# A change to a kernel

A Trainium2 kernel in raw Bass. Each change is traced through the code before it is run; then its result is given, and at the end why.

## The inputs

The reference program's inputs, by name, type and shape:

~~~text
x: float32 [8, 128, 256]
ctx_512: float32 [8, 128, 64]
g_xattn: float32 [2]
g_ffn: float32 [2]
L0_ffn_w_gate_up: float32 [1408, 256]
L0_ffn_w_down: float32 [256, 704]
L1_xattn_Wq: float32 [2048, 256]
L1_xattn_w_kc_q: float32 [16, 128, 192]
L1_xattn_w_kc_kv: float32 [16, 128, 64]
L1_xattn_W_qr: float32 [16, 192, 64]
L1_xattn_W_kr: float32 [16, 64, 64]
L1_xattn_Wo: float32 [256, 2048]
L1_ffn_w_up_q: int32 [1024, 256]
L1_ffn_w_up_scale: float32 [1024, 4]
L1_ffn_b_up: float32 [1024]
L1_ffn_w_up_lora_a: float32 [256, 16]
L1_ffn_w_up_lora_b: float32 [16, 1024]
L1_ffn_w_down_q: int32 [256, 1024]
L1_ffn_w_down_scale: float32 [256, 16]
L1_ffn_b_down: float32 [256]
L1_ffn_w_down_lora_a: float32 [1024, 16]
L1_ffn_w_down_lora_b: float32 [16, 256]
~~~

## The kernel

This version passes the check below. Parts that the changes do not touch are left out, as marked.

~~~python
from contextlib import ExitStack
import concourse.bass as bass
import numpy as np
from concourse import mybir
ACT = mybir.ActivationFunctionType
ALU = mybir.AluOpType
X = mybir.AxisListType.X
F32 = mybir.dt.float32
BF16 = mybir.dt.bfloat16
I32 = mybir.dt.int32
P = 128
NB, S, D = 8, 128, 256
DC = D // P
CTX = 64
LN_EPS = 1e-5
HD, KV, G = 8, 8, 4
KP = KV // 2
HQ = KV * G
SC0 = float(1.0 / np.sqrt(np.float32(HD)))
NSLOT = 6
KROWS = NSLOT * HD
MROWS = KROWS + 3
FI = 704
FO = 2 * FI
OC = FO // P
IC = (FI + P - 1) // P
ILAST = FI - (IC - 1) * P
QMAX = 127.0
MAGIC = 1.5 * 2.0 ** 23
QEPS = 1e-8
H1, DCQ, R = 16, 192, 64
HP = H1 // 2
QT = 4
PT2 = HP // QT
CW = 3 * P
SWAPS = ((0, 0, 32, 0, 96), (0, 32, 64, 1, 0), (0, 96, 32, 0, 0), (1, 0, 64, 0, 32),
         (2, 64, 64, 3, 32), (3, 0, 32, 3, 96), (3, 32, 64, 2, 64), (3, 96, 32, 3, 0))
FH = 1024
HC = FH // P
LR = 16
BLK = 64
def stacked_ffn_attention_kernel(nc, x, ctx_kv, g_xattn, g_ffn, w1, w2, wq, kcq, kckv, wqr_t, wkr_t, wo_t,
                                 upq_t, ups_t, b_up, up_a_t, up_b, dnq_t, dns_t, b_dn, dn_a_t, dn_b,
                                 ident_in, cosq, sinq, cosk, sink, out):
    with ExitStack() as stack:
        def sb(name, shape, dt=F32):
            return stack.enter_context(nc.sbuf_tensor(name, shape, dt))
        def psum(name):
            return stack.enter_context(nc.psum_tensor(name, [P, 1024], F32))
        def sem(name):
            return stack.enter_context(nc.semaphore(name))
        PA = [psum("PA0"), psum("PA1")]
        PB = [psum("PB0"), psum("PB1")]
# ... lines 54 to 70 left out
        WC = sb("WC", [P, DC, HP * CW])
        M = sb("M", [P, 2, HP, 4, 64])
        N2 = sb("N2", [P, HP, D])
        WU = sb("WU", [P, DC, FH])
        WD = sb("WD", [P, HC, D])
# ... lines 76 to 78 left out
        def take(words):
            used[0] += words
            return arena[:, used[0] - words:used[0]]
        area1 = take(9216)
        QC = [area1[:, i * 768:(i + 1) * 768] for i in (0, 1)]
        QS = [area1[:, i * 768:(i + 1) * 768] for i in (2, 3)]
# ... lines 85 to 95 left out
        PT = area0[:, 0:4096].rearrange("p (k c) -> p k c", k=KP)
        OT = area0[:, 4096:5120].rearrange("p (k c) -> p k c", k=2)
# ... lines 98 to 104 left out
        def share():
            late[0] += D
            return fold[0][:, late[0] - D:late[0]]
# ... lines 108 to 143 left out
        KR = sb("KR", [P, 2 * CTX])
# ... lines 145 to 153 left out
        def many(name, n):
            return [sem(f"{name}{i}") for i in range(n)]
# ... lines 156 to 172 left out
        pv0_full, ot_ready, oT_full = sem("pv0_full"), sem("ot_ready"), sem("oT_full")
# ... lines 174 to 191 left out
        def schedule(eng, before, step, after):
            before()
            step(0, True, False)
            with eng.Fori(1, NB - 1) as i:
                step(i, True, True)
            step(NB - 1, False, True)
            after()
        def schedule_q(eng, before, step, after):
            before()
            step(0, True, False, True)
            with eng.Fori(1, NB - 2) as i:
                step(i, True, True, True)
            step(NB - 2, True, True, False)
            step(NB - 1, False, True, False)
            after()
        def value(eng, n):
            return n if isinstance(n, int) else eng.snap(n)
        def wait(eng, s, n):
            if not (isinstance(n, int) and n <= 0):
                eng.wait_ge(s, n)
        def heads_in(hg):
            a = fold[hg // 2][:, (hg % 2) * 1792:(hg % 2 + 1) * 1792]
            return (a[:, 0:1024].rearrange("p (h d) -> p h d", h=4), a[:, 1024:1792].rearrange("p (h q) -> p h q", h=4))
        wqrT, wkrT = fold[0][0:64, 0:HP * CW], fold[0][0:64, HP * CW:HP * CW + H1 * R]
        def out_in(c):
            a = area1[:, 4096 + c * 2560:4096 + (c + 1) * 2560]
            return (a[:, 0:2048].rearrange("p (h d) -> p h d", h=8), a[:, 2048:2560].rearrange("p (h d) -> p h d", h=8))
        upq, ups = fold[1][:, 0:2048].bitcast(I32), fold[1][:, 2048:4096]
        dnq, dns = fold[0][:, 0:2048].bitcast(I32), fold[0][:, 2048:4096]
        def pairs(tile):
            return tile[:, 0:PT2 * CW].rearrange("p (a c) -> p a c", a=PT2)
# ... lines 223 to 225 left out
            def batch(dram, n):
                return (dram[n] if isinstance(n, int) else dram[bass.ds(n, 1)].rearrange("b s d -> (b s) d"))
            def load(dst, dram, n, s, *used):
                for u in used:
                    wait(sp, u, value(sp, n))
                sp.dma_start(dst[:], batch(dram, n)).then_inc(s, 16)
            def maxima0(n):
                wait(sp, mT0_ready, value(sp, n + 1))
                for e in range(2):
                    sp.dma_start(Qst[64 * e + KROWS:64 * e + MROWS, :, :], mT0[48 * e:48 * e + 48, :]).then_inc(l_mrow0, 16)
            def store(n):
                wait(sp, y_ready, value(sp, n + 2))
                sp.dma_start(batch(out, n), yo).then_inc(stored, 16)
            def load_heads(hg):
                a, b = heads_in(hg)
                sp.dma_start(a, wq[hg * 512:(hg + 1) * 512, :].rearrange("(h k) d -> k h d", k=P)).then_inc(l_heads[hg], 16)
                sp.dma_start(b, kcq[hg * 4:(hg + 1) * 4].rearrange("h k q -> k h q")).then_inc(l_heads[hg], 16)
            def folded(n):
                sp.wait_ge(fold_full[0], n)
                sp.wait_ge(fold_full[1], n)
# ... lines 246 to 293 left out
            def step(i, a, f, q):
                if a:
                    load(xr, x, i + 1, l_xr, x1_ready)
                    load(ctx1, ctx_kv, i + 1, l_ctx1, kr_ready)
                if q:
                    load(x0, x, i + 2, l_x0, sq_ready)
                if a:
                    maxima0(i + 1)
                if q:
                    load(ctx0, ctx_kv, i + 2, l_ctx0, v_ready, sk_ready)
                if f:
                    store(i - 1)
# ... lines 306 to 317 left out
            def power(n, v):
                wait(pool, ln_ve[n], v)
                nc.gpsimd.tensor_tensor(rv[n][:, 1:2], rv[n][:, 0:1], neghalf[:], ALU.pow).then_inc(ln_pow[n], 1)
# ... lines 321 to 325 left out
            def keys0(n):
                t, v = value(pool, n), value(pool, n + 1)
                wait(pool, l_ctx0, value(pool, 16 * n + 16))
                wait(pool, kT_full, t)
                nc.gpsimd.tensor_tensor(slots[:, :, :, 0, :], cv.unsqueeze(2).broadcast_to(twice), one2, ALU.mult).then_inc(k_part[0], 1)
                nc.gpsimd.tensor_tensor(slots[:, :, 1, 2, :], cv, one, ALU.mult)
                wait(pool, k_part[0], v)
                nc.gpsimd.tensor_tensor(rk1[:], cv, slots[:, :, 0, 0, :], ALU.subtract).then_inc(k_part[1], 1)
                wait(pool, k_part[1], v)
                nc.gpsimd.tensor_tensor(slots[:, :, :, 1, :], rk1[:].unsqueeze(2).broadcast_to(twice), one2, ALU.mult).then_inc(k_part[2], 1)
                wait(pool, k_part[2], v)
                nc.gpsimd.tensor_tensor(rk2[:], rk1[:], slots[:, :, 0, 1, :], ALU.subtract).then_inc(k_part[3], 1)
                wait(pool, k_part[3], v)
                nc.gpsimd.tensor_tensor(slots[:, :, 0, 2, :], rk2[:], one, ALU.mult).then_inc(sk_ready, 1)
            def values0(n):
                wait(pool, pv0_full, value(pool, n))
                nc.gpsimd.tensor_tensor(Vaug[:, :, 0:HD], cv, one, ALU.mult).then_inc(v_ready, 1)
            def probs1(v, e):
                wait(pool, rs1_ready[e], v)
                p = P1[:, e, :].rearrange("p (h s) -> p h s", s=P)
                nc.gpsimd.tensor_tensor(p, p, rs1[:, e * HP:(e + 1) * HP].unsqueeze(2).broadcast_to([P, HP, P]),
                                        ALU.mult).then_inc(p1_ready[e], 1)
            def keys1(n):
                v = value(pool, n + 1)
                wait(pool, l_ctx1, value(pool, 16 * n + 16))
                nc.gpsimd.tensor_tensor(kt1[:], ctx1[:], ck[:], ALU.mult).then_inc(kr_part[0], 1)
                nc.gpsimd.tensor_tensor(kt2[:, 0:32], ctx1[:, 32:64], sk[:, 0:32], ALU.mult)
                nc.gpsimd.tensor_tensor(kt2[:, 32:64], ctx1[:, 0:32], sk[:, 32:64], ALU.mult).then_inc(kr_part[1], 1)
                wait(pool, kr_part[0], v)
                wait(pool, kr_part[1], v)
                wait(pool, cxT_full[1], value(pool, n))
                nc.gpsimd.tensor_tensor(KR[:, 0:2 * CTX].rearrange("p (a c) -> p a c", a=2),
                                        kt1[:].unsqueeze(1).broadcast_to([P, 2, CTX]),
                                        kt2[:].unsqueeze(1).broadcast_to([P, 2, CTX]), ALU.add).then_inc(kr_ready, 1)
            def biases():
                n = FH + D
                row, ones3 = b3[0:3, :], onesf[0:3, 0:1].broadcast_to([3, n])
                def one_row(r):
                    return ident[0:3, r:r + 1].broadcast_to([3, n])
                steps = [0]
                def link(ins):
                    steps[0] += 1
                    ins.then_inc(bias_link, 1)
                    pool.wait_ge(bias_link, steps[0])
                pool.wait_ge(l_small, 16 * 6)
                link(nc.gpsimd.tensor_tensor(bs, b_in, ones3, ALU.mult))
                link(nc.gpsimd.tensor_tensor(row, bs, one_row(0), ALU.mult))
                for r in (1, 2):
                    link(nc.gpsimd.tensor_tensor(b_in, b_in, bs, ALU.subtract))
                    link(nc.gpsimd.tensor_tensor(bs, b_in, ones3, ALU.mult))
                    link(nc.gpsimd.tensor_tensor(b_part[:], bs, one_row(r), ALU.mult))
                    link(nc.gpsimd.tensor_tensor(row, row, b_part[:], ALU.add))
            def before():
                pool.wait_ge(pool_setup, 8)
                power(0, 1)
                keys0(0)
                values0(0)
                nc.gpsimd.memset(b3[:], 0.0).then_inc(pool_setup, 1)
                nc.gpsimd.memset(M[:], 0.0).then_inc(pool_setup, 1)
                pool.wait_ge(l_ident, 16)
                pool.wait_ge(l_const, 16 * 4)
                pool.wait_ge(pool_setup, 10)
                power(0, 2)
                keys0(1)
                biases()
                values0(1)
                power(1, 1)
            def step(i, a, f, q):
                u, v, w, x = value(pool, i), value(pool, i + 1), value(pool, i + 2), value(pool, i + 3)
                keys1(i)
                if f:
                    power(3, u)
                power(2, v)
                if q:
                    power(0, x)
                    keys0(i + 2)
                    values0(i + 2)
                probs1(v, 0)
                if a:
                    power(1, w)
                probs1(v, 1)
            schedule_q(pool, before, step, lambda: power(3, NB))
        @block.scalar
        def _(act):
            def gates():
                act.wait_ge(l_const, 16 * 4)
                nc.scalar.activation(tx[:], gx[:], ACT.Tanh).then_inc(gates_ready, 1)
                nc.scalar.activation(tf[:], gf[:], ACT.Tanh).then_inc(gates_ready, 1)
                act.wait_ge(gates_ready, 2)
            def fold_heads(hg):
                for c in range(DC):
                    act.wait_ge(fold_full[c], hg + 1)
                    nc.scalar.copy(WC[:, c, hg * 768:(hg + 1) * 768].rearrange("p (h q) -> p h q", h=4),
                                   PB[c][:].rearrange("p (h q) -> p h q", h=4)[:, :, 0:DCQ]).then_inc(fold_taken[c], 1)
            def scales0():
                act.wait_ge(w1q_ready, 1)
                act.wait_ge(w2q_ready, 1)
                for k in range(OC + 2):
                    sc = w1c[:, 1, k:k + 1] if k < OC else w2c[:, 1, k - OC:k - OC + 1]
                    nc.scalar.activation(diag[:, k, :], ident[:], ACT.Copy, scale=sc).then_inc(diag_ready, 1)
            def weights0():
                for c in range(DC):
                    act.wait_ge(ffn0_full, 1 + c)
                    nc.scalar.copy(W1T[:, c, :], PAb[c][:, 0:FO]).then_inc(ffn0_taken, 1)
                act.wait_ge(ffn0_full, 3)
                nc.scalar.copy(W2T[:, 0:IC - 1, :], PAb[0][:, 0:(IC - 1) * D].rearrange("p (c d) -> p c d", d=D))
                nc.scalar.copy(W2T[0:ILAST, IC - 1, :], PAb[0][0:ILAST, (IC - 1) * D:IC * D]).then_inc(ffn0_taken, 1)
                act.wait_ge(ffn0_full, 4)
                nc.scalar.copy(w1s_b[:, 0:1024], PA[1][:]).then_inc(ffn0_taken, 1)
                act.wait_ge(ffn0_full, 5)
                nc.scalar.copy(w1s_b[:, 1024:FO], PA[0][:, 0:FO - 1024]).then_inc(ffn0_taken, 1)
                act.wait_ge(ffn0_full, 6)
                nc.scalar.activation(w2s_b[:], PA[1][:, 0:D], ACT.Copy, scale=tf[:, 0:1]).then_inc(ffn0_taken, 1)
            def fold_rope():
                act.wait_ge(pool_setup, 10)
                act.wait_ge(fold_full[0], 5)
                src = PB[0][:].rearrange("p (a k c) -> p a k c", a=4, k=4)
                dst = M[:, 0, 0:4, :, :]
                nc.scalar.copy(dst[:, :, 0, :], src[:, :, 0, :])
                nc.scalar.copy(dst[:, :, 3, :], src[:, :, 3, :])
                nc.scalar.copy(dst[0:64, :, 1, :], src[0:64, :, 1, :])
                nc.scalar.copy(dst[64:128, :, 2, :], src[64:128, :, 2, :]).then_inc(fold_taken[0], 1)
            def fold_out(c):
                act.wait_ge(fold_full[c], 6)
                nc.scalar.copy(N2[:, 4 * c:4 * c + 4, :], PB[c][:].rearrange("p (a d) -> p a d", a=4)).then_inc(fold_taken[c], 1)
            def keys0(v):
                wait(act, kT_full, v)
                nc.scalar.copy(Kst[:], PAb[1][:, 1024:1024 + KP * P].rearrange("p (b s) -> p b s", s=P)).then_inc(kst_ready, 1)
            def queries0(v):
                wait(act, qT_full, v)
                nc.scalar.copy(Qst, PAb[0][:, 0:2048].rearrange("p (b s) -> p b s", s=P)).then_inc(qst_ready, 1)
            def maxima0(v):
                wait(act, mT0_full, v)
                nc.scalar.copy(mT0[:], PAb[0][0:3 * HQ, 0:P]).then_inc(mT0_ready, 1)
            def exp0(v, kp):
                wait(act, s0T_full[kp], v)
                nc.scalar.activation(PT[:, kp, :], PA[(kp + 1) % 2][:], ACT.Exp, scale=SC0).then_inc(exp0_done[kp], 1)
            def outputs0(v):
                wait(act, pv0_full, v)
                nc.scalar.copy(OT, PA[1][:].rearrange("p (k c) -> p k c", k=2)).then_inc(ot_ready, 1)
            def tokens0(v):
                wait(act, xqT_full, v)
                nc.scalar.activation(xqT, PA[1][:, 0:DC * P].rearrange("p (c s) -> p c s", s=P), ACT.Copy, bias=-MAGIC).then_inc(xqT_ready, 1)
            def tanh0(v):
                wait(act, gs_ready, v)
                nc.scalar.activation(th, gs, ACT.Tanh, scale=0.5).then_inc(th_ready, 1)
            def hidden0(v):
                wait(act, hqT_full[0], v)
                nc.scalar.activation(hqT[:, 0:4, :], PB[0][:, 0:512].rearrange("p (c s) -> p c s", s=P),
                                     ACT.Copy, bias=-MAGIC).then_inc(hqT_ready[0], 1)
                wait(act, hqT_full[1], v)
                nc.scalar.activation(hqT[:, 4, :], PB[0][:, 512:512 + P], ACT.Copy, bias=-MAGIC)
                nc.scalar.activation(hqT[0:ILAST, 5, :], PB[0][0:ILAST, 512 + P:512 + 2 * P],
                                     ACT.Copy, bias=-MAGIC).then_inc(hqT_ready[1], 1)
            def tokens1(v):
                wait(act, xT3_full, v)
                nc.scalar.copy(xT3, PB[0][:, 0:3 * P].rearrange("p (c s) -> p c s", s=P)).then_inc(xT3_ready, 1)
            def queries1(v, j):
                wait(act, qp_full[j], v)
                nc.scalar.copy(qp[:, j * PT2:(j + 1) * PT2, :],
                               PB[(j + 1) % 2][:, 768:1024].rearrange("p (a s) -> p a s", s=P)).then_inc(qp_ready[j], 1)
            def exp1(v, e):
                wait(act, nm1_ready[e], v)
                for p in range(HP):
                    k = e * HP + p
                    ins = nc.scalar.activation(P1[:, e, p * P:(p + 1) * P], PB[1 - e][:, p * P:(p + 1) * P], ACT.Exp,
                                               bias=nm1[:, k:k + 1], accum_out=sum1[:, k:k + 1])
                ins.then_inc(exp1_done[e], 1)
            def probs1(v, e):
                wait(act, pT_full[e], v)
                nc.scalar.copy(P1T[:, e, :], PB[1 - e][:]).then_inc(pT_ready[e], 1)
            def contexts1(v, half):
                wait(act, cxT_full[half], v)
                nc.scalar.copy(cxT[:, 4 * half:4 * half + 4, :],
                               PB[1][:, 512 * half:512 * half + 512].rearrange("p (a s) -> p a s", s=P)).then_inc(cxT_ready[half], 1)
            def ffn_tokens1(v):
                wait(act, xT4_full, v)
                nc.scalar.copy(xT4, PB[0][:, 512:512 + DC * P].rearrange("p (c s) -> p c s", s=P)).then_inc(xT4_ready, 1)
            def relu1(v, half):
                wait(act, up1_full[half], v)
                nc.scalar.activation(h2T[:, 4 * half:4 * half + 4, :],
                                     PB[1][:, 512 * half:512 * half + 512].rearrange("p (c s) -> p c s", s=P),
                                     ACT.Relu).then_inc(h2T_ready[half], 1)
            def before():
                fold_heads(0)
                queries0(1)
                keys0(1)
                fold_heads(1)
                fold_heads(2)
                maxima0(1)
                fold_heads(3)
                for kp in range(KP):
                    exp0(1, kp)
                gates()
                fold_rope()
                scales0()
                weights0()
                act.wait_ge(sq_ready, 2)
                outputs0(1)
                fold_out(0)
            def step(i, a, f):
                u, v, w = value(act, i), value(act, i + 1), value(act, i + 2)
                tokens0(v)
                if f:
                    contexts1(u, 0)
                tanh0(v)
                if f:
                    contexts1(u, 1)
                else:
                    fold_out(1)
                if a:
                    queries0(w)
                    keys0(w)
                hidden0(v)
                if f:
                    ffn_tokens1(u)
                    relu1(u, 0)
                tokens1(v)
                if f:
                    relu1(u, 1)
                queries1(v, 0)
                if a:
                    maxima0(w)
                queries1(v, 1)
                if a:
                    exp0(w, 0)
                    exp0(w, 1)
                queries1(v, 2)
                if a:
                    exp0(w, 2)
                    exp0(w, 3)
                queries1(v, 3)
                if a:
                    outputs0(w)
                exp1(v, 0)
                exp1(v, 1)
                probs1(v, 0)
                probs1(v, 1)
            def after():
                contexts1(NB, 0)
                contexts1(NB, 1)
                ffn_tokens1(NB)
                relu1(NB, 0)
                relu1(NB, 1)
            schedule(act, before, step, after)
        @block.vector
        def _(dve):
            setup = [0]
            def step_of_setup(ins):
                setup[0] += 1
                ins.then_inc(dve_setup, 1)
                dve.wait_ge(dve_setup, setup[0])
            def row_scales(w_in, c):
                step_of_setup(nc.vector.tensor_reduce(c[:, 0, :], w_in, X, ALU.max, apply_absolute_value=True))
                step_of_setup(nc.vector.tensor_scalar(c[:, 1, :], c[:, 0, :], 1.0 / QMAX, QEPS, ALU.mult, ALU.max))
                step_of_setup(nc.vector.reciprocal(c[:, 2, :], c[:, 1, :]))
            def quantise(w_in, wq_out, c, n, ready):
                for k in range(n):
                    ins = nc.vector.tensor_scalar(w_in[:, k, :], w_in[:, k, :], c[:, 2, k:k + 1], MAGIC, ALU.mult, ALU.add)
                step_of_setup(ins)
                nc.vector.tensor_scalar(wq_out, w_in, MAGIC, None, ALU.subtract).then_inc(ready, 1)
            def fold_rope():
                dve.wait_ge(pool_setup, 10)
                dve.wait_ge(fold_full[1], 5)
                src = PB[1][:].rearrange("p (a k c) -> p a k c", a=4, k=4)
                dst = M[:, 0, 4:8, :, :]
                nc.vector.tensor_copy(dst[:, :, 0, :], src[:, :, 0, :])
                nc.vector.tensor_copy(dst[:, :, 3, :], src[:, :, 3, :])
                nc.vector.tensor_copy(dst[0:64, :, 1, :], src[0:64, :, 1, :])
                nc.vector.tensor_copy(dst[64:128, :, 2, :], src[64:128, :, 2, :]).then_inc(fold_taken[1], 1)
            def dequantise_up():
                dve.wait_ge(l_up, 16 * 5)
                step_of_setup(nc.vector.scalar_tensor_tensor(WU[:].rearrange("p c h -> p (c h)"), upq, -7.5, ups, ALU.add, ALU.mult))
            def fold_up():
                for c in range(DC):
                    dve.wait_ge(fold_lora, 1 + c)
                    nc.vector.tensor_tensor(WU[:, c, :], WU[:, c, :], PB[c][:], ALU.add).then_inc(lora_added, 1)
            def dequantise_down():
                dve.wait_ge(l_dn, 16 * 3)
                step_of_setup(nc.vector.scalar_tensor_tensor(WD[:].rearrange("p c d -> p (c d)"), dnq, -7.5, dns, ALU.add, ALU.mult))
                nc.vector.memset(yo[:, 2:3], 0.0).then_inc(down_dequantised, 1)
            def fold_down(c):
                dve.wait_ge(fold_lora, 3 + c)
                half = WD[:, 4 * c:4 * c + 4, :].rearrange("p c d -> p (c d)")
                nc.vector.tensor_tensor(half, half, PB[1][:], ALU.add).then_inc(lora_added, 1)
            def clear():
                nc.vector.memset(yo[:, 0:1], 0.0).then_inc(stored, 16)
                nc.vector.memset(yo[:, 1:2], 0.0).then_inc(y_ready, 1)
                dve.wait_ge(gates_ready, 2)
            def link(ins):
                linked[1] += 1
                ins.then_inc(dve_link, 1)
                wait(dve, dve_link, linked[0] + linked[1])
            def statistics(n, src):
                link(nc.vector.bn_stats(st[n][:, 0:6], src))
                nc.vector.memset(st[n][:, 6:7], 0.0)
                link(nc.vector.bn_aggr(mv[n][:], st[n][:, 0:6]))
                nc.vector.tensor_scalar(rv[n][:, 0:1], mv[n][:, 1:2], LN_EPS, None, ALU.add).then_inc(ln_ve[n], 1)
                link(nc.vector.tensor_scalar(rv[n][:, 2:3], mv[n][:, 1:2], LN_EPS, -0.5, ALU.add, ALU.mult))
            def apply(n, v, parts):
                half, y0, a, y1 = rv[n][:, 2:3], rv[n][:, 1:2], rv[n][:, 3:4], rv[n][:, 4:5]
                wait(dve, ln_pow[n], v)
                link(nc.vector.scalar_tensor_tensor(a, y0, half, y0, ALU.mult, ALU.mult))
                link(nc.vector.scalar_tensor_tensor(y1, a, 1.5, y0, ALU.add, ALU.mult))
                for dst, part in parts:
                    ins = nc.vector.tensor_scalar(dst, part, mv[n][:, 0:1], y1, ALU.subtract, ALU.mult)
                return ins
            def normalise(n, v, src, parts):
                statistics(n, src)
                return apply(n, v, parts)
            def minus_parts(m_in, nm, r1, r2, ready):
                link(nc.vector.tensor_scalar(nm(0), m_in, -1.0, None, ALU.mult))
                link(nc.vector.scalar_tensor_tensor(r1, m_in, -1.0, nm(0), ALU.mult, ALU.subtract))
                link(nc.vector.tensor_copy(nm(1), r1))
                link(nc.vector.tensor_tensor(r2, r1, nm(1), ALU.subtract))
                nc.vector.tensor_copy(nm(2), r2).then_inc(ready, 1)
            def scale_of(src, c):
                link(nc.vector.tensor_reduce(c[:, 0:1], src, X, ALU.max, apply_absolute_value=True))
                link(nc.vector.tensor_scalar(c[:, 1:2], c[:, 0:1], 1.0 / QMAX, QEPS, ALU.mult, ALU.max))
                link(nc.vector.reciprocal(c[:, 2:3], c[:, 1:2]))
            linked = [0, 0]
            def queries0(v):
                wait(dve, l_x0, value(dve, 16 * v))
                to, of = xh1[:].rearrange("p (k g e) d -> p e k g d", k=KP, g=G), x0[:].rearrange("p (k e g d) -> p e k g d", k=KP, e=2, g=G)
                link(normalise(0, v, x0[:], [(to[:, e], of[:, e]) for e in range(2)]))
            def query_parts0(v, scratch):
                rq1, rq2 = scratch
                qv = Sq[:, :, 0:KROWS].rearrange("p h (a d) -> p h a d", d=HD)
                wait(dve, qT_full, value(dve, v - 1))
                link(nc.vector.tensor_copy(qv[:, :, 0:3, :], xh1[:].unsqueeze(2).broadcast_to([P, HQ, 3, HD])))
                link(nc.vector.tensor_tensor(rq1, xh1[:], qv[:, :, 0, :], ALU.subtract))
                link(nc.vector.tensor_copy(qv[:, :, 3:5, :], rq1.unsqueeze(2).broadcast_to([P, HQ, 2, HD])))
                link(nc.vector.tensor_tensor(rq2, rq1, qv[:, :, 3, :], ALU.subtract))
                nc.vector.tensor_copy(qv[:, :, 5, :], rq2).then_inc(sq_ready, 1)
            def maximum0(v, kp):
                wait(dve, s0_full[kp], v)
                nc.vector.tensor_reduce(mx0[:].rearrange("p (e k g) -> p e k g", e=2, k=KP)[:, :, kp, :],
                                        PA[kp % 2][:].rearrange("p (e g s) -> p e g s", e=2, s=P), X, ALU.max).then_inc(max0_done[kp], 1)
            def maxima0(v):
                for kp in range(KP):
                    wait(dve, max0_done[kp], v)
                mx, r1, r2 = (t[:].rearrange("p (e h) -> p e h", e=2) for t in (mx0, mr1, mr2))
                minus_parts(mx, lambda c: nm0[:, :, c, :], r1, r2, nm0_ready)
            def residual0(v):
                o = PA[0][:].rearrange("p (a g j c) -> p a g j c", a=2, g=G, j=4)
                wait(dve, oT_full, v)
                link(nc.vector.reciprocal(rs0[:], o[:, :, :, :, HD]))
                for a in range(2):
                    ins = nc.vector.tensor_tensor(at0.rearrange("p (a j g d) -> p a j g d", a=2, j=4, g=G)[:, a],
                                                  o[:, a].rearrange("p g j c -> p j g c")[:, :, :, 0:HD],
                                                  rs0[:, a].rearrange("p g j -> p j g").unsqueeze(3).broadcast_to([P, 4, G, HD]),
                                                  ALU.mult)
                link(ins)
                wait(dve, l_xr, value(dve, 16 * v))
                nc.vector.scalar_tensor_tensor(x1, at0, tx[:, 0:1], xr[:], ALU.mult, ALU.add).then_inc(x1_ready, 1)
                wait(dve, x1_ready, v)
            def tokens0(v):
                link(apply(1, v, [(xh2, x1)]))
                scale_of(xh2, qx)
                nc.vector.tensor_scalar(qx[:, 3:4], qx[:, 1:2], 0.5, None, ALU.mult)
                nc.vector.tensor_scalar(xqm, xh2, qx[:, 2:3], MAGIC, ALU.mult, ALU.add).then_inc(xq_ready, 1)
            def hidden0(v):
                wait(dve, gate_full, v)
                nc.vector.scalar_tensor_tensor(gs, PA[0][:, 0:FI], qx[:, 1:2], w1s_b[:, 0:FI], ALU.mult, ALU.mult).then_inc(gs_ready, 1)
                wait(dve, up_full, v)
                nc.vector.scalar_tensor_tensor(us, PA[1][:, 0:FI], qx[:, 3:4], w1s_b[:, FI:FO], ALU.mult, ALU.mult).then_inc(us_ready, 1)
                wait(dve, gs_ready, v)
                wait(dve, us_ready, v)
                link(nc.vector.tensor_tensor(gu, gs, us, ALU.mult))
                wait(dve, th_ready, v)
                link(nc.vector.scalar_tensor_tensor(hm, th, 1.0, gu, ALU.add, ALU.mult))
                scale_of(hm, qh)
                nc.vector.tensor_scalar(hqm, hm, qh[:, 2:3], MAGIC, ALU.mult, ALU.add).then_inc(hq_ready, 1)
            def residual1(v, f):
                if f:
                    wait(dve, x3_ready, value(dve, v - 1))
                wait(dve, dn0_full, v)
                nc.vector.scalar_tensor_tensor(dn0, PB[0][:, 0:D], qh[:, 1:2], w2s_b[:], ALU.mult, ALU.mult).then_inc(dn0_ready, 1)
                wait(dve, dn0_ready, v)
                nc.vector.tensor_tensor(x2, x1, dn0, ALU.add).then_inc(x2_ready, 1)
            def tokens1(v):
                wait(dve, x2_ready, v)
                normalise(2, v, x2, [(xh3, x2)]).then_inc(xh3_ready, 1)
            def rope1(v, j, f):
                if not f and j == 0:
                    dve.wait_ge(l_tables, 32)
                tile = pairs(PB[(j + 1) % 2])
                wait(dve, ql_full[j], v)
                if j >= 2:
                    wait(dve, qp_full[j - 2], v)
                for dst, table in ((QC[j % 2], cq), (QS[j % 2], sq)):
                    ins = nc.vector.tensor_tensor(pairs(dst), tile, table[:].unsqueeze(1).broadcast_to([P, PT2, CW]), ALU.mult)
                ins.then_inc(qs_ready[j], 1)
            def maxima1(v):
                for e in range(2):
                    r = slice(e * HP, (e + 1) * HP)
                    wait(dve, s1_full[e], v)
                    nc.vector.tensor_reduce(mx1[:, r], PB[1 - e][:].rearrange("p (h s) -> p h s", s=P),
                                            X, ALU.max).then_inc(max1_done[e], 1)
                    wait(dve, max1_done[e], v)
                    nc.vector.tensor_scalar(nm1[:, r], mx1[:, r], -1.0, None, ALU.mult).then_inc(nm1_ready[e], 1)
            def sums1(v, e):
                wait(dve, exp1_done[e], v)
                nc.vector.reciprocal(rs1[:, e * HP:(e + 1) * HP], sum1[:, e * HP:(e + 1) * HP]).then_inc(rs1_ready[e], 1)
            def residual2(v):
                wait(dve, y_ready, v)
                wait(dve, o1_full, v)
                nc.vector.scalar_tensor_tensor(x3, PB[0][:, 0:D], tx[:, 1:2], x2, ALU.mult, ALU.add).then_inc(x3_ready, 1)
            def ffn_statistics1(v):
                wait(dve, x3_ready, v)
                statistics(3, x3)
            def ffn_tokens1(v):
                apply(3, v, [(xh4, x3)]).then_inc(xh4_ready, 1)
            def result(v):
                wait(dve, y_full, v)
                wait(dve, stored, value(dve, 16 * v))
                nc.vector.scalar_tensor_tensor(yo, PA[1][:, 512:512 + D], tf[:, 1:2], x3, ALU.mult, ALU.add).then_inc(y_ready, 1)
            def before():
# ... lines 744 to 764 left out
                statistics(1, x1)
                tokens0(1)
                linked[0], linked[1] = linked[1], 0
            LINKS = 40
            def step(i, a, f, q):
                full = a and f and q
                if full:
                    first = linked[0]
                    linked[0] = value(dve, first + (i - 1) * LINKS)
                u, v, w, x = value(dve, i), value(dve, i + 1), value(dve, i + 2), value(dve, i + 3)
                hidden0(v)
                if not f:
                    fold_down(0)
                if f:
                    residual2(u)
                    ffn_statistics1(u)
                    ffn_tokens1(u)
                residual1(v, f)
                tokens1(v)
                if not f:
                    fold_down(1)
                if a:
                    maximum0(w, 0)
                    maximum0(w, 1)
                rope1(v, 0, f)
                if a:
                    maximum0(w, 2)
                rope1(v, 1, f)
                if a:
                    maximum0(w, 3)
                    maxima0(w)
                rope1(v, 2, f)
                if q:
                    queries0(x)
                rope1(v, 3, f)
                if q:
                    query_parts0(x, late_parts)
                maxima1(v)
                sums1(v, 0)
                if a:
                    residual0(w)
                    statistics(1, x1)
                sums1(v, 1)
                if a:
                    tokens0(w)
                if f:
                    result(u)
                if full:
                    assert linked[1] == LINKS
                    linked[0], linked[1] = first + (NB - 3) * LINKS, 0
                else:
                    linked[0], linked[1] = linked[0] + linked[1], 0
            def after():
                residual2(NB)
                ffn_statistics1(NB)
                ffn_tokens1(NB)
                result(NB)
            schedule_q(dve, before, step, after)
        @block.tensor
        def _(pe):
            def mm(out_, lhsT, rhs, start=True, stop=True):
                return nc.tensor.matmul(out_, lhsT, rhs, start=start, stop=stop, skip_group_check=True)
            def fold_heads(hg):
                pe.wait_ge(l_heads[hg], 32)
                a, b = heads_in(hg)
                for c in range(DC):
                    if hg:
                        pe.wait_ge(fold_taken[c], hg)
                    for h in range(4):
                        ins = mm(PB[c][:, h * 256:h * 256 + DCQ], a[:, h, c * P:(c + 1) * P], b[:, h, :])
                    ins.then_inc(fold_full[c], 1)
            def weights0_up():
                pe.wait_ge(w1q_ready, 1)
                for c in range(DC):
                    pe.wait_ge(exp0_done[3 - c], 1)
                    for k in range(OC):
                        ins = nc.tensor.transpose(PAb[c][:, k * P:(k + 1) * P], w1q[:, k, c * P:(c + 1) * P], ident_b[:])
                    ins.then_inc(ffn0_full, 1)
# ... lines 843 to 871 left out
            def fold_out(c):
                pe.wait_ge(l_out[c], 32)
                pe.wait_ge(lora_added, 1 + c)
                a, b = out_in(c)
                for h in range(8):
                    e = 64 * (h % 2)
                    ins = mm(PB[c][e:e + 64, (h // 2) * D:(h // 2 + 1) * D], b[:, h, :], a[:, h, :])
                ins.then_inc(fold_full[c], 1)
            def fold_up():
                pe.wait_ge(l_small, 16 * 6)
                for c in range(DC):
                    pe.wait_ge(fold_taken[c], 5)
                    for h in range(2):
                        ins = mm(PB[c][:, h * 512:(h + 1) * 512], lu_a[:, c * P:(c + 1) * P], lu_b[:, h * 512:(h + 1) * 512])
                    ins.then_inc(fold_lora, 1)
            def fold_down(c):
                if c == 0:
                    pe.wait_ge(fold_taken[1], 6)
                else:
                    pe.wait_ge(lora_added, 3)
                for h in range(4):
                    k = c * 4 + h
                    ins = mm(PB[1][:, h * D:(h + 1) * D], ld_a[:, k * P:(k + 1) * P], ld_b[:])
                ins.then_inc(fold_lora, 1)
# ... lines 896 to 909 left out
            def scores0(v, kp):
                if kp == 0:
                    wait(pe, qst_ready, v)
                    wait(pe, kst_ready, v)
                if kp >= 2:
                    wait(pe, max0_done[kp - 2], v)
                for g in range(G):
                    for e in range(2):
                        r = slice(64 * e, 64 * e + KROWS)
                        ins = mm(PA[kp % 2][:, e * 512 + g * P:e * 512 + (g + 1) * P], Qst[r, kp * G + g, :], Kst[r, kp, :])
                ins.then_inc(s0_full[kp], 1)
            def maxima0(v):
                wait(pe, nm0_ready, v)
                nc.tensor.transpose(PAb[0][0:3 * HQ, 0:P], nm0[:].rearrange("p e c h -> p (e c h)"), ident_b[:]).then_inc(mT0_full, 1)
            def scores0T(v, kp):
                if kp == 0:
                    wait(pe, mT0_ready, v)
                    wait(pe, l_mrow0, value(pe, 32 * v))
                if kp >= 2:
                    wait(pe, exp0_done[kp - 2], v)
                for e in range(2):
                    r = slice(64 * e, 64 * e + MROWS)
                    ins = mm(PA[(kp + 1) % 2][:, e * 512:(e + 1) * 512], Kst[r, kp, :], Qst[r, kp * G:(kp + 1) * G, :])
                ins.then_inc(s0T_full[kp], 1)
            def values0(v):
                wait(pe, v_ready, v)
                wait(pe, exp0_done[2], v)
                wait(pe, exp0_done[3], v)
                for k in range(KV):
                    j = 32 * (k % 4)
                    ins = mm(PA[1][j:j + 32, (k // 4) * 512:(k // 4 + 1) * 512], Vaug[:, k, :], PT[:, k // 2, (k % 2) * 512:(k % 2 + 1) * 512])
                ins.then_inc(pv0_full, 1)
            def outputs0(v):
                wait(pe, ot_ready, v)
                for b in range(8):
                    ins = nc.tensor.transpose(PA[0][:, b * P:(b + 1) * P], OT[:, b // 4, (b % 4) * P:(b % 4 + 1) * P], ident[:])
                ins.then_inc(oT_full, 1)
            def tokens0(v):
                wait(pe, xq_ready, v)
                for c in range(DC):
                    ins = nc.tensor.transpose(PA[1][:, c * P:(c + 1) * P], xqm[:, c * P:(c + 1) * P], ident[:])
                ins.then_inc(xqT_full, 1)
            def gate_up0(v):
                wait(pe, xqT_ready, v)
                wait(pe, y_ready, value(pe, v - 1))
                for half, full in ((0, gate_full), (1, up_full)):
                    for a, b in ((0, 512), (512, FI)):
                        for c in range(DC):
                            ins = mm(PA[half][:, a:b], xqT[:, c, :], W1T[:, c, half * FI + a:half * FI + b], c == 0, c == DC - 1)
                    ins.then_inc(full, 1)
            def hidden0(v, f):
                wait(pe, hq_ready, v)
                if not f:
                    pe.wait_ge(fold_taken[0], 6)
                else:
                    wait(pe, x3_ready, value(pe, v - 1))
                for c in range(IC):
                    w = P if c < IC - 1 else ILAST
                    ins = nc.tensor.transpose(PB[0][0:w, c * P:(c + 1) * P], hqm[:, c * P:c * P + w], ident[:])
                    if c == 3:
                        ins.then_inc(hqT_full[0], 1)
                ins.then_inc(hqT_full[1], 1)
            def down0(v):
                for c in range(IC):
                    if c in (0, 4):
                        wait(pe, hqT_ready[c // 4], v)
                    w = P if c < IC - 1 else ILAST
                    ins = mm(PB[0][:, 0:D], hqT[0:w, c, :], W2T[0:w, c, :], c == 0, c == IC - 1)
                ins.then_inc(dn0_full, 1)
            def tokens1(v):
                wait(pe, xh3_ready, v)
                wait(pe, kr_ready, v)
                for c in range(DC):
                    nc.tensor.transpose(PB[0][:, c * P:(c + 1) * P], xh3[:, c * P:(c + 1) * P], ident[:])
                nc.tensor.transpose(PB[0][:, DC * P:(DC + 1) * P], KR[:, 0:P], ident[:]).then_inc(xT3_full, 1)
            def latent1(v, j, f):
                if not f and j == 0:
                    pe.wait_ge(l_sines, 16 * len(SWAPS))
                    pe.wait_ge(bias_link, 10)
                    pe.wait_ge(lora_added, 4)
                if j == 0:
                    wait(pe, xT3_ready, v)
                    if f:
                        wait(pe, h2T_ready[0], value(pe, v - 1))
                tile = PB[(j + 1) % 2]
                for k in range(PT2 * 3):
                    if j == 0 and f and k == 4:
                        wait(pe, h2T_ready[1], value(pe, v - 1))
                    if j >= 2 and k == 4:
                        wait(pe, qp_ready[j - 2], v)
                    w0 = (j * PT2 * 3 + k) * P
                    for c in range(DC):
                        ins = mm(tile[:, k * P:(k + 1) * P], WC[:, c, w0:w0 + P], xT3[:, c, :], c == 0, c == DC - 1)
                ins.then_inc(ql_full[j], 1)
            def project1(v, j):
                tile = PB[(j + 1) % 2]
                wait(pe, qs_ready[j], v)
                for a in range(PT2):
                    p = j * PT2 + a
                    o = tile[:, 768 + a * P:768 + (a + 1) * P]
                    for cs, q in enumerate((QC[j % 2], QS[j % 2])):
                        q0 = a * CW
                        mm(o[0:64, :], M[:, cs, p, 0, :], q[:, q0:q0 + P], cs == 0, False)
                        mm(o[64:128, :], M[:, cs, p, 3, :], q[:, q0 + 2 * P:q0 + 3 * P], cs == 0, False)
                    for cs, q in enumerate((QC[j % 2], QS[j % 2])):
                        ins = mm(o, M[:, cs, p, 1:3, :].rearrange("p k c -> p (k c)"), q[:, a * CW + P:a * CW + 2 * P], False, cs == 1)
                ins.then_inc(qp_full[j], 1)
            def scores1(v, e):
                r = slice(64 * e, 64 * e + 64)
                wait(pe, qp_ready[2 + e], v)
                for p in range(HP):
                    if e == 0 and p == 6:
                        wait(pe, qp_ready[3], v)
                    ins = mm(PB[1 - e][:, p * P:(p + 1) * P], qp[r, p, :], xT3[r, DC, :])
                ins.then_inc(s1_full[e], 1)
            def probs1(v, e):
                wait(pe, p1_ready[e], v)
                for p in range(HP):
                    ins = nc.tensor.transpose(PB[1 - e][:, p * P:(p + 1) * P], P1[:, e, p * P:(p + 1) * P], ident[:])
                ins.then_inc(pT_full[e], 1)
            def contexts1(v):
                wait(pe, pT_ready[0], v)
                wait(pe, pT_ready[1], v)
                for half in range(2):
                    for e in range(2):
                        ins = mm(PB[1][64 * e:64 * e + 64, half * 512:(half + 1) * 512], KR[:, CTX:2 * CTX],
                                 P1T[:, e, half * 512:(half + 1) * 512])
                    ins.then_inc(cxT_full[half], 1)
            def outputs1(v):
                for p in range(HP):
                    if p % 4 == 0:
                        wait(pe, cxT_ready[p // 4], v)
                    ins = mm(PB[0][:, 0:D], cxT[:, p, :], N2[:, p, :], p == 0, p == HP - 1)
                ins.then_inc(o1_full, 1)
            def ffn_tokens1(v):
                wait(pe, xh4_ready, v)
                for c in range(DC):
                    ins = nc.tensor.transpose(PB[0][:, 512 + c * P:512 + (c + 1) * P], xh4[:, c * P:(c + 1) * P], ident[:])
                ins.then_inc(xT4_full, 1)
            def up1(v, half):
                if half == 0:
                    wait(pe, xT4_ready, v)
                for k in range(4 * half, 4 * half + 4):
                    o = PB[1][:, k * P:(k + 1) * P]
                    for c in range(DC):
                        mm(o, WU[:, c, k * P:(k + 1) * P], xT4[:, c, :], c == 0, False)
                    ins = mm(o, b3[:, k * P:(k + 1) * P], ones_b[:], False, True)
                ins.then_inc(up1_full[half], 1)
            def down1(v, half):
                y = PA[1][:, 512:512 + D]
                wait(pe, h2T_ready[half], v)
                for k in range(4 * half, 4 * half + 4):
                    mm(y, h2T[:, k, :], WD[:, k, :], k == 0, False)
                if half == 1:
                    mm(y, ones_b[:], b3[:, FH:FH + D], False, True).then_inc(y_full, 1)
            def before():
                pe.wait_ge(pool_setup, 8)
                fold_heads(0)
                pe.wait_ge(l_ident, 16)
                pe.wait_ge(dve_setup, 1)
                stacks0(1)
                fold_heads(1)
                for kp in range(KP):
                    scores0(1, kp)
                fold_heads(2)
                maxima0(1)
                fold_heads(3)
                for kp in range(KP):
                    scores0T(1, kp)
                fold_rope()
                weights0_up()
                weights0_down()
                fold_up()
                pe.wait_ge(ffn0_taken, 6)
                values0(1)
                outputs0(1)
                fold_out(0)
            def step(i, a, f):
                u, v, w = value(pe, i), value(pe, i + 1), value(pe, i + 2)
                tokens0(v)
                if f:
                    contexts1(u)
                gate_up0(v)
                if f:
                    outputs1(u)
                else:
                    fold_out(1)
                if a:
                    stacks0(w)
                if not f:
                    fold_down(0)
                hidden0(v, f)
                if a:
                    scores0(w, 0)
                down0(v)
                if a:
                    scores0(w, 1)
                if f:
                    ffn_tokens1(u)
                    up1(u, 0)
                else:
                    fold_down(1)
                tokens1(v)
                if f:
                    up1(u, 1)
                if a and f:
                    scores0(w, 2)
                latent1(v, 0, f)
                if a and not f:
                    scores0(w, 2)
                latent1(v, 1, f)
                project1(v, 0)
                if a:
                    scores0(w, 3)
                latent1(v, 2, f)
                if a:
                    maxima0(w)
                project1(v, 1)
                latent1(v, 3, f)
                if a:
                    scores0T(w, 0)
                    scores0T(w, 1)
                project1(v, 2)
                if a:
                    scores0T(w, 2)
                    scores0T(w, 3)
                project1(v, 3)
                scores1(v, 0)
                if a:
                    values0(w)
                scores1(v, 1)
                if a:
                    outputs0(w)
                if f:
                    down1(u, 0)
                probs1(v, 0)
                if f:
                    down1(u, 1)
                probs1(v, 1)
            def after():
                contexts1(NB)
                outputs1(NB)
                ffn_tokens1(NB)
                up1(NB, 0)
                up1(NB, 1)
                down1(NB, 0)
                down1(NB, 1)
            schedule(pe, before, step, after)
def rope_table(length, dim):
    inv = (1.0 / np.float32(10000.0) ** (np.arange(0, dim, 2, dtype=np.float32) / np.float32(dim))).astype(np.float32)
    f = np.arange(length, dtype=np.float32)[:, None] * inv[None, :]
    return np.repeat(np.sin(f), 2, axis=-1).astype(np.float32), np.repeat(np.cos(f), 2, axis=-1).astype(np.float32)
def rope_constants():
    sin, cos = rope_table(S, DCQ)
    half = DCQ // 2
    partner = np.concatenate([sin[:, half:], -sin[:, :half]], axis=1)
    def rows(tab):
        two = np.concatenate([tab, tab], axis=1).T.reshape(3, P, S)
        return np.ascontiguousarray(two.transpose(1, 0, 2).reshape(P, CW))
    sin_k, cos_k = rope_table(S, CTX)
    sin_k = np.concatenate([-sin_k[:, :CTX // 2], sin_k[:, CTX // 2:]], axis=1)
    return rows(cos), rows(partner), cos_k, np.ascontiguousarray(sin_k)
def kernel(x, ctx_512, g_xattn, g_ffn, L0_ffn_w_gate_up, L0_ffn_w_down, L1_xattn_Wq, L1_xattn_w_kc_q, L1_xattn_w_kc_kv,
           L1_xattn_W_qr, L1_xattn_W_kr, L1_xattn_Wo, L1_ffn_w_up_q, L1_ffn_w_up_scale, L1_ffn_b_up, L1_ffn_w_up_lora_a,
           L1_ffn_w_up_lora_b, L1_ffn_w_down_q, L1_ffn_w_down_scale, L1_ffn_b_down, L1_ffn_w_down_lora_a,
           L1_ffn_w_down_lora_b):
    import concourse.bacc as bacc
    from concourse.bass_utils import run_bass_kernel_spmd
    a = np.asarray
    cosq, sinq, cosk, sink = rope_constants()
    arrays = {
        "x": a(x), "ctx": a(ctx_512), "g_xattn": a(g_xattn), "g_ffn": a(g_ffn),
        "w1": a(L0_ffn_w_gate_up), "w2": a(L0_ffn_w_down),
        "wq": a(L1_xattn_Wq), "kcq": a(L1_xattn_w_kc_q), "kckv": a(L1_xattn_w_kc_kv),
        "wqr_t": a(L1_xattn_W_qr).reshape(H1 * DCQ, R).T,
        "wkr_t": a(L1_xattn_W_kr).reshape(H1 * CTX, R).T,
        "wo_t": a(L1_xattn_Wo).reshape(D, H1, P).transpose(2, 1, 0),
        "upq_t": a(L1_ffn_w_up_q).T, "ups_t": a(L1_ffn_w_up_scale).T, "b_up": a(L1_ffn_b_up),
        "up_a_t": a(L1_ffn_w_up_lora_a).T, "up_b": a(L1_ffn_w_up_lora_b),
        "dnq_t": a(L1_ffn_w_down_q).T, "dns_t": a(L1_ffn_w_down_scale).T, "b_dn": a(L1_ffn_b_down),
        "dn_a_t": a(L1_ffn_w_down_lora_a).T, "dn_b": a(L1_ffn_w_down_lora_b),
        "ident": np.eye(P, dtype=np.float32), "cosq": cosq, "sinq": sinq, "cosk": cosk, "sink": sink,
    }
    arrays = {f"in_{k}": np.ascontiguousarray(v) for k, v in arrays.items()}
    nc = bacc.Bacc("TRN2", target_bir_lowering=False, num_devices=1)
    args = [nc.dram_tensor(k, v.shape, mybir.dt.from_np(v.dtype), kind="ExternalInput").ap() for k, v in arrays.items()]
    out = nc.dram_tensor("out_0", (NB, S, D), F32, kind="ExternalOutput").ap()
    stacked_ffn_attention_kernel(nc, *args, out)
    r = run_bass_kernel_spmd(nc, [arrays], core_ids=[0])
    return r.results[0]["out_0"]
~~~

## The check

Each version is built for the chip and then run in the instruction-level simulator with its race detector on. The run must end, and the outputs must be finite and agree with the reference within bounds. A version can fail by a data race, a semaphore race, a deadlock, NaN or inf, wrong values, a read of memory that it has not written, or a refusal by the build. The simulator fills memory that was never written with NaN and refuses most reads of bytes that still belong to an earlier tile.

## Change 1, to the kernel above

~~~diff
--- before.py
+++ after.py
@@ -522,17 +522,16 @@
                 weights0()
                 act.wait_ge(sq_ready, 2)
                 outputs0(1)
+                tokens0(1)
                 fold_out(0)
             def step(i, a, f):
                 u, v, w = value(act, i), value(act, i + 1), value(act, i + 2)
-                tokens0(v)
                 if f:
                     contexts1(u, 0)
-                tanh0(v)
-                if f:
                     contexts1(u, 1)
                 else:
                     fold_out(1)
+                tanh0(v)
                 if a:
                     queries0(w)
                     keys0(w)
@@ -555,11 +554,13 @@
                     exp0(w, 2)
                     exp0(w, 3)
                 queries1(v, 3)
+                exp1(v, 0)
                 if a:
                     outputs0(w)
-                exp1(v, 0)
                 exp1(v, 1)
                 probs1(v, 0)
+                if a:
+                    tokens0(w)
                 probs1(v, 1)
             def after():
                 contexts1(NB, 0)
@@ -1083,14 +1084,13 @@
                 pe.wait_ge(ffn0_taken, 6)
                 values0(1)
                 outputs0(1)
+                tokens0(1)
                 fold_out(0)
             def step(i, a, f):
                 u, v, w = value(pe, i), value(pe, i + 1), value(pe, i + 2)
-                tokens0(v)
+                gate_up0(v)
                 if f:
                     contexts1(u)
-                gate_up0(v)
-                if f:
                     outputs1(u)
                 else:
                     fold_out(1)
@@ -1138,13 +1138,15 @@
                 if a:
                     values0(w)
                 scores1(v, 1)
-                if a:
-                    outputs0(w)
                 if f:
                     down1(u, 0)
+                if a:
+                    outputs0(w)
                 probs1(v, 0)
                 if f:
                     down1(u, 1)
+                if a:
+                    tokens0(w)
                 probs1(v, 1)
             def after():
                 contexts1(NB)
~~~

### Trace

1. Hunks in order.
 - ACT `before`: `tokens0(1)` now sits before `fold_out(0)` (xqT_full, PA[1] columns 0:256, xqT, xqT_ready).
 - ACT `step` head: `tokens0(v)` is removed. Both contexts1 halves, or fold_out(1), now precede `tanh0(v)` (PB[1], cxT, gs, th).
 - ACT `step` tail: `exp1(v, 0)` moves ahead of `outputs0(w)`, and `tokens0(w)` goes between the two probs1 calls (PB[1], PA[1], OT, xqT).
 - PE `before`: `tokens0(1)` is added after `outputs0(1)`.
 - PE `step` head: `tokens0(v)` is removed, and `gate_up0(v)` precedes contexts1 or fold_out(1) (PA[0], PA[1], PB[1]).
 - PE `step` tail: `down1(u, 0)` now precedes `outputs0(w)`, and `tokens0(w)` follows `down1(u, 1)` (PA[1], PA[0], ot_ready, h2T_ready).

2. Prologue: can tokens0(1) block? PE waits `xq_ready` 1, which DVE's `tokens0(1)` at the end of its `before` supplies. Part of that `before` is left out. The printed tail `statistics(1, x1)`, `tokens0(1)` comes after residual0's data, which needs only oT_full, already issued by PE. ACT then waits xqT_full 1 and next fold_full[0] 6, in PE's order. No printed cycle appears.

3. Step head, i=0: gate_up0(1) waits xqT_ready 1 and y_ready 0. Its PA[0] write follows DVE's residual0 read through xq_ready then xqT_ready. ACT does fold_out(1), then tanh0(1). PE issues gate_up0 and then fold_out(1), whose fold_full[1] reaches 6, so ACT proceeds to tanh0. DVE's hidden0 waits th_ready 1 and only afterwards reaches fold_down(0). This closes. For i=3, v=4, u=3: gate_up0(4) waits y_ready 3. `clear` gives 1 and result(1), result(2) give 3; result(2) belongs to step 2, so that closes as well. contexts1(3) then fills PB[1], ACT drains it before tanh0(4), and gs_ready does not depend on that drain.

4. Tail, i=0, for a cycle: PE issues scores1(1,0), values0(2), scores1(1,1), outputs0(2). ACT's exp1(1,0) needs nm1_ready[0], from s1_full[0], which precedes values0(2). ACT then reads PA[1] and raises ot_ready to 2. PE outputs0(2) raises oT_full, and DVE residual0(2) continues. PE probs1(1,0) needs Pool's p1_ready[0], from rs1_ready[0], which DVE raises before residual0. PE tokens0(2) needs xq_ready 2, which needs power(1,2) on Pool, issued after Pool probs1(1,0). ACT's tokens0(2) follows pT_full[0]. No cycle.

5. Does tokens0(w) on PE collide in PA[1]? Its transposes write columns 0:256, the first 2 KiB bank. down1's y is at 512:768, the second bank. DVE `result` reads only that second bank while ACT's tokens0 reads the first. The Trainium skill's PSUM page makes collision a matter of bank and quadrant, so the banks keep these apart. The earlier ACT read of PA[1] by outputs0(w) is behind `wait(pe, ot_ready, v)` in PE outputs0(w). This closes. Where xqT lies in SBUF is left out.

6. Tail, i=1, first trip with f true: u=1, v=2, w=3. PE issues:
 - values0(3): `mm(PA[1][j:j + 32, (k // 4) * 512:...]`, k=4..7 filling columns 512:1024 on all partitions, then pv0_full 3;
 - scores1(2,1): writes PB[0], waits qp_ready[3] ≥ 2;
 - down1(1,0): `wait(pe, h2T_ready[half], v)` with value 1, then `mm(y, h2T[:, k, :], WD[:, k, :], k == 0, False)` into PA[1] columns 512:768;
 - outputs0(3): `wait(pe, ot_ready, v)` with value 3.
 ACT reads the PV result by `nc.scalar.copy(OT, PA[1][:]...)` after pv0_full 3, covering columns 0:1024. Is the down1 write ordered after that read?

7. Candidate waits before down1(1,0): h2T_ready[0] ≥ 1 was met by relu1(1,0), early in ACT's step 1. qp_ready[3] ≥ 2 comes from queries1(2,3), which ACT issues before exp1(2,0) and outputs0(3). exp0_done[2], [3] in values0 are earlier still. None follows the copy. The only signal from it is ot_ready 3, now waited one block too late. The unchanged order had that wait ahead of down1(u,0).

8. The moved exp1(2,0) widens the gap: ACT must wait for DVE's maxima and run eight activations before the copy, while PE is free to issue four matmuls. Without ordering, the first matmul (k == 0, start) overwrites columns 512:768 of PV data for later heads, or meets the ACT read in the same bank and quadrants. Wrong attention values may follow, but the unordered pair is present on every schedule. The same recurs for i=2..6; at i=7 `a` is false, so there is no PV read.

9. Remaining: down1(u,1) comes after outputs0(w)'s wait and is clean. The y accumulation now spans outputs0's transposes, which target PA[0], so its written bits survive.

10. Forecast: no printed deadlock precedes step i=1, where PE's down1(1,0) write to PA[1][:, 512:768] and ACT's outputs0(3) read of PA[1] have no ordering. A data race is met first; wrong values are only its consequence.

Verdict before the run: it fails with a data race (chance of passing: 3 in 100).

### Result

The version failed with a data race.

~~~text
PsumBankConflict: PSUM bank conflict (core 0): Activation READ(PA1) and the earlier PE WRITE(PA1) both use PSUM bank 3, partitions 0-31, and nothing orders them: the earlier instruction is PE instruction #694 and engine Activation is only synchronized with PE instructions through #682.
Prior Instruction I-2318 :  PE Matmult out=[dt.float32@PA1_set+512:[[1024, 128], [1, 256]]] in=[dt.float32@WD_set+768:[[2048, 128], [1, 256]], dt.float32@arena_set+8576:[[26496, 128], [1, 128]]] start_tensor_calc=False stop_tensor_calc=False tile_size=(128, 128) tile_position=(0, 0) 
Current Instruction I-579 : ACT TensorCopy wait:S[pv0_full]>=R[Activation_tmp_532] out=[dt.float32@arena_set+13312:[[26496, 128], [1, 1024]]] in=[dt.float32@PA1_set:[[1024, 128], [1, 1024]]]  update:S[ot_ready]++1
~~~

## Trying a fix

Steps 6 and 7 found this: the message's PE write at `PA1_set+512` is `down1(u, 0)`, its last WD block, and ACT's copy is `outputs0(w)`. A repair can put the `ot_ready` wait, inside PE's `outputs0(w)`, before `down1(u, 0)` again.

~~~diff
--- before.py
+++ after.py
@@ -1139,8 +1139,8 @@
                     values0(w)
                 scores1(v, 1)
+                if a:
+                    outputs0(w)
                 if f:
                     down1(u, 0)
-                if a:
-                    outputs0(w)
                 probs1(v, 0)
                 if f:
~~~

`outputs0(w)` waits for `ot_ready`, so ACT has read both banks of PA[1] before `down1(u, 0)` writes. ACT's preceding `exp1(v, 0)` needs only `s1_full[0]`, already issued, so no cycle appears. The later `tokens0(w)` uses the other bank. The remaining risk is the left-out placement of `xqT`, now written before `probs1(v, 1)`; the trip at i=0 likely exercised it without a complaint. Chance of passing: 88 in 100.

The patched version passed the check.

The run confirms that PE's `ot_ready` wait ahead of `down1(u, 0)` cures the fault; no chip ran it. The patch gives up only the move of that block before `outputs0(w)`. A separate `ot_ready` wait before `down1(u, 0)` would order the same. "needs only `s1_full[0]`" is false: `exp1(v, 0)` waits for `nm1_ready[0]`, which DVE's `maxima1` raises. The remark on `xqT` guesses at a left-out layout.

## Why change 1 failed

The rule is that a PE write and another engine's read in one PSUM bank × quadrant must be ordered, and that a write which reuses the read's columns must be ordered after that read. The Trainium skill's PSUM page states that PE writing and ScalarE reading one bank × quadrant at once raises `PSUM_COLLISION` with wrong reads. Before the change, the wait inside PE's `outputs0(w)` stood ahead of both `down1` calls. A chip is exposed to harm, though timing decides each run (not run).

The trace in hindsight. Steps 6 and 7 decided it, and the message confirms their pair. One clause of step 2 is too narrow: it says that `residual0`'s data needs only `oT_full`, but `residual0` also waits for `l_xr`, and `tokens0` waits for `ln_pow[1]`. Neither wait bears on the verdict. The message's register-valued wait places the pair in the loop, but does not print the trip, so i=1 rests on the code. The patched version keeps the early `tokens0(w)` and `gate_up0(v)`, and on ACT it keeps `exp1(v, 0)` ahead of `outputs0(w)`. Its pass settles the simulator side of the doubts in steps 2 and 5, and bears out that the orders in steps 3 and 4 close without a cycle. Step 2 rested partly on DVE's left-out `before`.

To carry over. When a PE block is moved across another that shares a PSUM tensor, check whether the crossed block held the wait for the other engine's last read of that tensor. Compare the full columns of that read with the moved write, bank by bank.
